# A change to a kernel

A Trainium2 kernel in raw Bass. Each change is traced through the code before it is run; then its result is given, and at the end why.

## The inputs

From the reference program:

~~~python
kernel_name = 'mk_gnn_preln_d4_gnn_r32_c6fd5d'
~~~

The reference program's inputs, by name, type and shape:

~~~text
x: float32 [3125, 64]
src: int32 [103125]
dst: int32 [103125]
edge_attr_64: float32 [103125, 64]
edge_attr_64_n2: float32 [103125, 64]
edge_type_8: int32 [103125]
edge_weight: float32 [103125]
L0_gnn_W_self: float32 [2, 64, 64]
L0_gnn_W_neigh: float32 [2, 64, 64]
L0_gnn_b_neigh: float32 [2, 64]
L1_gnn_a_mu0: float32 [64]
L1_gnn_a_ls0: float32 [64]
L1_gnn_a_mu1: float32 [64]
L1_gnn_a_ls1: float32 [64]
L1_gnn_W0: float32 [64, 64]
L1_gnn_b0: float32 [64]
L1_gnn_W1: float32 [64, 64]
L1_gnn_b1: float32 [64]
L2_gnn_W1l: float32 [64, 320]
L2_gnn_b1l: float32 [320]
L2_gnn_W1r: float32 [64, 320]
L2_gnn_b1r: float32 [320]
L2_gnn_att1: float32 [5, 64]
L2_gnn_bias1: float32 [64]
L2_gnn_W2l: float32 [64, 320]
L2_gnn_b2l: float32 [320]
L2_gnn_W2r: float32 [64, 320]
L2_gnn_b2r: float32 [320]
L2_gnn_att2: float32 [5, 64]
L2_gnn_bias2: float32 [64]
L2_gnn_Wfc: float32 [64, 64]
L2_gnn_bfc: float32 [64]
L3_gnn_W1: float32 [8, 64, 64]
L3_gnn_Q1: float32 [8, 64, 4]
L3_gnn_K1: float32 [8, 64, 4]
L3_gnn_b1: float32 [64]
L3_gnn_W2: float32 [8, 64, 64]
L3_gnn_Q2: float32 [8, 64, 4]
L3_gnn_K2: float32 [8, 64, 4]
L3_gnn_b2: float32 [64]
~~~

## The kernel

This version passes the check below. Parts that the changes do not touch are left out, as marked.

~~~python
import concourse.bass as bass
from concourse import mybir
from concourse.alu_op_type import AluOpType as ALU
from contextlib import ExitStack
F32 = mybir.dt.float32
BF16 = mybir.dt.bfloat16
I32 = mybir.dt.int32
ACT = mybir.ActivationFunctionType
AX = mybir.AxisListType.X
P = 128
N = 3125
E = 103125
D = 64
BN = 125
# ... lines 15 to 18 left out
NS = NT * P
# ... lines 20 to 22 left out
U = K * HALF
TURNS = NCH // U
# ... lines 25 to 30 left out
BANK = 512
R = 8
HA = 5
HR = 4
# ... lines 35 to 37 left out
SLOPE = 0.2
FAR = -1e30
SRC, SRC_TYPE, DLOC, WEIGHT, SRC_LO, SRC_HI, TYPE, SRC_FIFTH = range(8)
assert NCH * C >= E + NB * C and NCH % U == 0 and NS >= NCH
def build(nc, io, out):
    ctx = ExitStack()
    with ctx:
        phase = [0]
        def sb(name, shape, dt=F32, stack=ctx, side=None):
            return stack.enter_context(nc.sbuf_tensor(f"{name}_{phase[0]}", shape, dt, side=side))
        def pb(name, shape, dt=F32, stack=ctx):
            return stack.enter_context(nc.psum_tensor(f"{name}_{phase[0]}", shape, dt))
        def sem(name):
            return ctx.enter_context(nc.semaphore(name))
# ... lines 52 to 56 left out
        xl_table = nc.dram_tensor("xl_table", [N, HA * D + HA], F32, kind="Internal").ap()
# ... lines 58 to 60 left out
        stash_a = nc.dram_tensor("stash_a", [NG, P, HALF * (HA * D + HA)], F32, kind="Internal").ap()
# ... lines 62 to 71 left out
        att_bc = sb("att_bc", [P, 2, HA * D])
        w2 = sb("w2", [D + 1, 4, HA * D])
# ... lines 74 to 92 left out
        def link(ins):
            steps[0] += 1
            ins.then_inc(dve_step, 1)
            nc.vector.wait_ge(dve_step, steps[0])
# ... lines 97 to 117 left out
            def at(self, n):
                return self.base + self.credit + n
# ... lines 120 to 129 left out
        def norm(act, dve, part_of, st_tiles, scale=None):
# ... lines 131 to 139 left out
            link(v.tensor_tensor(cen[:, :, :], X[:, :, :], mean[:, :].unsqueeze(2).to_broadcast([BN, NB, D]), ALU.subtract))
# ... lines 141 to 147 left out
            for g in range(NB // NW):
                some = slice(NW * g, NW * (g + 1))
                v.scalar_tensor_tensor(H[:, some, :], cen[:, some, :], 0.0, var[:, some].unsqueeze(2).to_broadcast([BN, NW, D]),
# ... lines 151 to 158 left out
        with st:
# ... lines 160 to 199 left out
            ps_cnt = pb("ps_cnt", [P, BANK], F32, st)
            ps_row = pb("ps_row", [P, BANK], F32, st)
            ps_turn = pb("ps_turn", [P, 2, 2 * BANK], F32, st)
            with nc.Block() as block:
                @block.sync
                def _(sp):
# ... lines 206 to 217 left out
                    for n in range(2):
                        sp.dma_start(att_bc[:, n, :], io[f"L2_gnn_att{n + 1}"].rearrange("h f -> (h f)").partition_broadcast(P)).then_inc(s_x, 16)
# ... lines 220 to 245 left out
                def _(pool):
# ... lines 247 to 254 left out
                    for t in range(NT):
                        pool.indirect_dma_start(got[:, t, :, :].rearrange("p c a -> p (c a)"), None, meta,
                                                bass.IndirectOffsetOnAxis(e0i[:, t:t + 1], 0)).then_inc(s_got, 16)
# ... lines 258 to 289 left out
                def _(dve):
# ... lines 291 to 315 left out
                    link(v.tensor_tensor(cmp[:, :, :], cid[:, :].unsqueeze(2).to_broadcast([P, NT, NB]),
                                         cs[:, :].unsqueeze(1).to_broadcast([P, NT, NB]), ALU.is_ge))
                    link(v.tensor_reduce(be[:, 0, :], cmp[:, :, :], AX, ALU.add))
                    link(v.tensor_scalar(be[:, 0, :], be[:, 0, :], -1.0, None, ALU.add))
                    link(v.tensor_tensor(prod[:, :, :], cmp[:, :, :], dpad[:, :].unsqueeze(1).to_broadcast([P, NT, NB]), ALU.mult))
                    link(v.tensor_reduce(padc[:, :], prod[:, :, :], AX, ALU.add))
                    link(v.tensor_tensor(prod[:, :, :], cmp[:, :, :], nb[:, :].unsqueeze(1).to_broadcast([P, NT, NB]), ALU.mult))
# ... lines 323 to 328 left out
                    for b in range(PER, NB, PER):
                        link(v.tensor_scalar(later[:, :], be[:, 0, :], float(b), float(BANK - PER * (D + 1)), ALU.is_ge, ALU.mult))
# ... lines 331 to 425 left out
        chunk_done = Counted("chunks_done", U)
# ... lines 427 to 429 left out
        dest_made = Counted("dest_rows_made")
        z_made = Counted("z_made", 16)
# ... lines 432 to 438 left out
        def blocks_of(chunk, n, row=None, most=NB - 1):
            return nc.values_load_multi_w_load_instructions(
                (rows[0:1, 0, :] if row is None else row)[:, bass.ds(chunk, n)], engines=[mybir.EngineType.PE], min_val=0, max_val=most,
# ... lines 442 to 444 left out
        def chunks_free(engine, i, k):
            engine.wait_ge(chunk_done.sem, chunk_done.at((i - 1) * U + HALF * (k + 1)))
# ... lines 447 to 450 left out
        def keep_index(act, IDX, index, i, k):
            nc.scalar.activation(IDX[:, k, :], index[:, bass.ds(i * U + HALF * k, HALF)], ACT.Copy).then_inc(index_kept.sem, 1)
        def gather_loop(pool, G, width, table, IDX, free, count=HALF):
            with pool.Fori(0, TURNS) as i:
                for k in range(K):
# ... lines 456 to 459 left out
                    for q in range(count):
                        pool.indirect_dma_start(G[:, HALF * k + q, 0:width], None, table,
                                                bass.IndirectOffsetOnAxis(IDX[:, k, q:q + 1], 0)
                                                ).then_inc(gathered[k].sem, 16)
        def make_onehots(S, i, k, pos):
            return nc.vector.tensor_tensor(
                S[:, group_of(k), :], pos[:, 0:BN].unsqueeze(1).to_broadcast([P, HALF, BN]),
                dloc[:, bass.ds(i * U + HALF * k, HALF)].unsqueeze(2).to_broadcast([P, HALF, BN]), ALU.is_equal)
        def load_onehots(sp, S, i, k):
            sp.dma_start(S[:, group_of(k), :].rearrange("p c d -> p (c d)"),
                         onehots_dram[bass.ds(K * i + k, 1), :, :].rearrange("o p r -> (o p) r")).then_inc(onehots_in[k].sem, 16)
        def zero_sums(ps, zero, banks):
            for k in range(banks):
                nc.tensor.matmul(ps[:, k * BANK:(k + 1) * BANK], zero[:, 0:P], zero[:, :], start=True, stop=True)
        def sum_chunk(ps_sum, S, j, M, width, at):
            return nc.tensor.matmul(ps_sum[0:BN, bass.ds(at, width)], S[:, j, :], M,
# ... lines 476 to 487 left out
        def dense(cat, k, pieces, take, before=None, after=None, sp_program=None, between=None, act_between=None, also=None, slices=None):
            phase[0] += 1
            es = ExitStack()
            with es:
                catT = sb("catT", [P, 2, P], F32, es)
                ps_t = pb("ps_t", [P, 2, BANK], F32, es)
                ps_o = pb("ps_o", [P, 2, 2, BANK], F32, es)
# ... lines 495 to 558 left out
        def bcn(ap):
            return ap.unsqueeze(1).to_broadcast([BN, NB, D])
        def bcd(ap):
            return ap.unsqueeze(2).to_broadcast([BN, NB, D])
# ... lines 563 to 582 left out
        def load_low_row(sp, LR, i, k, fetch=FETCH):
            sp.wait_ge(low_made.sem, low_made.at(K * (i - 1) + k + 1))
            sp.dma_start(LR[0:BN, k, :], low_rows[bass.ds(K * i + k, 1), HALF - fetch:HALF, :].rearrange("o q c -> (o q c)").partition_broadcast(BN)
# ... lines 586 to 598 left out
        def make_low_onehots(dve, LR, OT, HI, ids, i, k, fetch=FETCH, fifths=None):
# ... lines 600 to 602 left out
            v.tensor_tensor(OT[0:BN, k, :, :, :], LR[0:BN, k, :].rearrange("p (g e) -> p g e", e=P).unsqueeze(2).to_broadcast([BN, fetch, FIVE, P]),
                            ids[0:BN, 0:FIVE].unsqueeze(1).unsqueeze(3).to_broadcast([BN, fetch, FIVE, P]), ALU.is_equal).then_inc(low_made.sem, 1)
            v.tensor_tensor(HI[:, k, :, :], pos[:, 0:FIVE].unsqueeze(1).to_broadcast([P, fetch, FIVE]),
                            (fifth_all if fifths is None else fifths)[:, bass.ds(i * U + HALF * k + HALF - fetch, fetch)].unsqueeze(2).to_broadcast([P, fetch, FIVE]),
                            ALU.is_equal).then_inc(high_made.sem, 1)
        def pick_rows(dve, HI, BR, ps_G, G, i, k, fetch=FETCH, rows_of=None):
# ... lines 609 to 611 left out
            if rows_of is None:
                chunks_free(dve, i, k)
                dest = G[:, HALF * k + HALF - fetch:HALF * (k + 1), :]
# ... lines 615 to 617 left out
            for g in range(fetch):
                dve.wait_ge(row_picked.sem, row_picked.at(fetch * n + g - 1))
                dve.wait_ge(bank_made.sem, bank_made.at(fetch * n + g + 1))
                v.tensor_tensor(BR[:, (fetch * k + g) % 2, :, :], ps_G[:, (fetch * k + g) % 2, 0:D * FIVE].rearrange("p (f b) -> p f b", b=FIVE),
                                HI[:, k, g, :].unsqueeze(1).to_broadcast([P, D, FIVE]), ALU.mult).then_inc(bank_picked.sem, 1)
# ... lines 623 to 632 left out
        def weighted_sums(CAT, inv_deg, has, hist):
            phase[0] += 1
            es = ExitStack()
            with es:
                IDX = sb("index", [P, K, HALF], I32, es)
                W = sb("weights", [P, K, HALF], F32, es)
                G = sb("gathered_rows", [P, U, D], F32, es)
                M = sb("messages", [P, U, D + 1], F32, es)
                S = sb("onehots", [P, U, BN], F32, es)
                if hist:
                    Lo = sb("onehots_low", [P, U, BN], BF16, es)
                    Hi = sb("onehots_high", [P, U, NB], BF16, es)
                else:
                    SN = sb("onehots_narrow", [P, U, BN], BF16, es)
                    ST = sb("onehots_turned", [P, U, P], BF16, es)
                zero = sb("zero_bank", [P, BANK], F32, es)
# ... lines 649 to 655 left out
                ps_G = pb("ps_G", [P, 2, BANK], F32, es)
                ps_sum = pb("ps_sum", [P, 4 * BANK], F32, es)
                ps_hist = pb("ps_hist", [P, BANK], F32, es) if hist else None
                ids = pb("ps_ids", [P, BANK], F32, es)
                ps_pos = ids[:, FIVE:FIVE + P]
                ps_T = pb("ps_T", [P, HALF, P], BF16, es) if not hist else None
                ready, finished, placed = (once(x) for x in ("set_up", "loop_over", "places_loaded"))
                with nc.Block() as block:
# ... lines 664 to 675 left out
                    def _(pool):
                        gather_loop(pool, G, D, node_table, IDX, chunks_free, HALF - FETCH)
                    @block.scalar
                    def _(act):
                        for k in range(K):
                            keep_index(act, IDX, src_all, 0, k)
                        with act.Fori(0, TURNS) as i:
                            for k in range(K):
                                n = K * i + k
                                if hist:
                                    act.wait_ge(onehot_made.sem, onehot_made.at(n + 1))
                                    act.dma_start(onehots_dram[bass.ds(n, 1), :, :].rearrange("o p r -> (o p) r"),
                                                  S[:, group_of(k), :].rearrange("p c d -> p (c d)")).then_inc(stashed[k].sem, 16)
                                else:
# ... lines 690 to 695 left out
                                    act.dma_start(turned_dram[bass.ds(n, 1), :, :].rearrange("o p r -> (o p) r"),
                                                  ST[0:BN, group_of(k), :].rearrange("p c s -> p (c s)")).then_inc(stashed[k].sem, 16)
                                nc.scalar.activation(W[:, k, :], weight_all[:, bass.ds(i * U + HALF * k, HALF)], ACT.Copy).then_inc(weights_kept.sem, 1)
# ... lines 699 to 701 left out
                                for q in range(HALF):
                                    last = nc.scalar.activation(M[:, HALF * k + q, 0:D], G[:, HALF * k + q, :], ACT.Copy,
# ... lines 704 to 707 left out
                    def _(dve):
# ... lines 709 to 716 left out
                        pick_rows(dve, HI, BR, ps_G, G, 0, 0)
                        def turn(i, last_turn):
                            for k in range(K):
                                if hist:
                                    chunks_free(dve, i, k)
                                    dve.wait_ge(stashed[k].sem, stashed[k].at(16 * i))
                                    for tile, field, w in ((Lo, low_all, BN), (Hi, high_all, NB)):
                                        v.tensor_tensor(tile[:, group_of(k), :],
                                                        ps_pos[:, 0:w].unsqueeze(1).to_broadcast([P, HALF, w]),
                                                        field[:, bass.ds(i * U + HALF * k, HALF)].unsqueeze(2).to_broadcast([P, HALF, w]), ALU.is_equal)
# ... lines 727 to 729 left out
                                if not (last_turn and k == K - 1):
                                    pick_rows(dve, HI, BR, ps_G, G, i, k + 1)
# ... lines 732 to 736 left out
                        banks = [(slice(b, min(b + PER, NB)), ps_sum[0:BN, b // PER * BANK:b // PER * BANK + (min(b + PER, NB) - b) * (D + 1)]
# ... lines 738 to 747 left out
                        for some, ps in banks:
                            last = v.tensor_tensor(CAT[:, some, D:2 * D], ps[:, :, 0:D],
                                                   inv_deg[:, some].unsqueeze(2).to_broadcast([BN, ps.shape[1], D]), ALU.mult)
                        link(last)
                    @block.tensor
                    def _(pe):
# ... lines 754 to 762 left out
                        def turn(i, last_turn):
                            for k in range(K):
                                n = K * i + k
                                if k % 2 == 0:
                                    at = blocks_of(i * U + HALF * k, PAIR, places[0:1, :], (NB - 1) * (D + 1) + (NB - 1) // PER * (BANK - PER * (D + 1)))
# ... lines 768 to 792 left out
                        else:
                            nc.tensor.matmul(ps_sum[:, 3 * BANK + 3 * P:4 * BANK], zero[:, 0:P], zero[:, 0:P], start=False, stop=True,
# ... lines 795 to 804 left out
        def attribute_sums(AGG, attr, mu, spread, norm_in):
            phase[0] += 1
            es = ExitStack()
            with es:
                IDX = sb("index", [P, K, HALF], I32, es)
                G = sb("gathered_rows", [P, U, D], F32, es)
                A = sb("attributes", [P, U, D], F32, es)
                M = sb("messages", [P, U, D], F32, es)
                S = sb("onehots", [P, U, BN], F32, es)
                zero = sb("zero_bank", [P, BANK], F32, es)
# ... lines 815 to 820 left out
                ps_G = pb("ps_G", [P, 2, BANK], F32, es)
                ps_sum = pb("ps_sum", [P, 4 * BANK], F32, es)
                ps_A = pb("ps_A", [P, HALF, D], F32, es)
                ps_c = pb("ps_c", [P, BANK], F32, es)
                ids = ps_c[:, 2 * D:2 * D + FIVE]
                ready, finished = (once(x) for x in ("set_up", "loop_over"))
                with nc.Block() as block:
                    def load_attributes(queue, engine, i, k, q):
                        first = nc.values_load_multi_w_load_instructions(
                            rows[0:1, 1, bass.ds(i * U + HALF * k + q, 4)], engines=[engine],
                            min_val=0, max_val=E - 1, skip_runtime_bounds_check_because="clipped to E - 1")[1]
                        for r in range(4):
                            queue.dma_start(A[:, HALF * k + q + r, :], attr[bass.ds(first[r], C), :]).then_inc(attr_loaded[k].sem, 16)
# ... lines 834 to 850 left out
                    def _(pool):
                        gather_loop(pool, G, D, node_table, IDX, chunks_free, HALF - FETCH)
                    @block.vector
                    def _(dve):
# ... lines 855 to 862 left out
                        pick_rows(dve, HI, BR, ps_G, G, 0, 0)
                        def turn(i, last_turn):
                            for k in range(K):
                                n = K * i + k
                                dve.wait_ge(attr_loaded[k].sem, attr_loaded[k].at(16 * HALF * (i + 1)))
                                v.tensor_tensor(A[:, group_of(k), :], A[:, group_of(k), :], ps_c[:, 0:D].unsqueeze(1).to_broadcast([P, HALF, D]),
# ... lines 869 to 871 left out
                                v.tensor_tensor(ps_A[:, :, :], A[:, group_of(k), :], ps_c[:, D:2 * D].unsqueeze(1).to_broadcast([P, HALF, D]),
# ... lines 873 to 876 left out
                                v.tensor_tensor(M[:, group_of(k), :], G[:, group_of(k), :], ps_A[:, :, :], ALU.mult).then_inc(msg_made.sem, 1)
                                if not (last_turn and k >= K - 2):
                                    make_low_onehots(dve, LR, OT, HI, ids, i, k + 2)
                                if not (last_turn and k == K - 1):
                                    pick_rows(dve, HI, BR, ps_G, G, i, k + 1)
# ... lines 882 to 887 left out
                    def _(pe):
# ... lines 889 to 894 left out
                        def turn(i, last_turn):
                            for k in range(K):
                                n = K * i + k
                                if k % 2 == 0:
                                    at = blocks_of(i * U + HALF * k, PAIR)
# ... lines 900 to 909 left out
                        nc.tensor.matmul(ps_sum[:, 3 * BANK + 3 * P:4 * BANK], zero[:, 0:P], zero[:, 0:P], start=False, stop=True,
# ... lines 911 to 941 left out
        with ls:
# ... lines 943 to 947 left out
            for l in range(2):
# ... lines 949 to 952 left out
                def between(dve, b):
                    ready_rows(dve, b, lambda some: nc.vector.scalar_tensor_tensor(
                        H[:, some, :], H[:, some, :], 0.0, norm_of[:, 0, some].unsqueeze(2).to_broadcast([BN, NW, D]), ALU.max, ALU.mult))
# ... lines 956 to 977 left out
        row_masks_dram = nc.dram_tensor("row_masks", [HA, 6 * NS], F32, kind="Internal").ap()
        PEN_L, PEN_R, CONT, LAST = range(4)
        ROW_L, ROW_R, ROW_C, LINK_L, LINK_R, LINK_C = range(6)
        def segments_phase():
            phase[0] += 1
            es = ExitStack()
            with es:
                masks = sb("masks", [P, 4, NT, C], F32, until_stored, "right")
                row_m = sb("row_masks", [HA, 6, NS], F32, until_stored, "right")
                ends = sb("ends", [P, 2, NT, HA], F32, es)
                ends_r = sb("ends_r", [HA, 2, NS], F32, es)
                single = sb("single", [HA, NS], F32, es)
                link_n = sb("link_n", [HA, NS], F32, es)
                ps_r = pb("ps_r", [P, 2, 2 * BANK], F32, es)
                ps_c = pb("ps_c", [P, BANK], F32, es)
                ps_w = pb("ps_w", [P, BANK], F32, es)
                ends_made, ends_turned, links_made, links_turned, masks_made, masks_stored, products = (once(x) for x in (
                    "ends_made", "ends_turned", "links_made", "links_turned", "masks_made", "masks_stored", "weight_products"))
                with nc.Block() as block:
                    @block.vector
                    def _(dve):
                        v = nc.vector
                        link(v.tensor_copy(ends[:, 0, :, :], key[:, :, 0].unsqueeze(2).to_broadcast([P, NT, HA])))
                        v.tensor_copy(ends[:, 1, :, :], key[:, :, C - 1].unsqueeze(2).to_broadcast([P, NT, HA])).then_inc(ends_made, 1)
# ... lines 1002 to 1008 left out
                        link(v.tensor_copy(ends_r[:, :, :], ps_r[0:HA, :, 0:NS]))
# ... lines 1010 to 1022 left out
                        link(v.tensor_scalar(masks[:, LAST, :, C - 1], ps_c[:, 0:NT * HA].rearrange("p (t h) -> p t h", h=HA)[:, :, 0],
# ... lines 1024 to 1028 left out
                    def _(pe):
                        pe.wait_ge(ends_made, 1)
                        for k in range(2):
                            for t in range(NT):
                                last = nc.tensor.transpose(ps_r[0:HA, k, t * P:(t + 1) * P], ends[:, k, t, :], ident[:, :])
# ... lines 1034 to 1041 left out
                        for t in range(NT):
                            last = nc.tensor.transpose(ps_c[:, t * HA:(t + 1) * HA], link_n[:, t * P:(t + 1) * P], ident[0:HA, 0:HA])
# ... lines 1044 to 1070 left out
        def softmax_phase(SCORE, heads, leaky, with_self, masks, last_at=None):
            phase[0] += 1
            es = ExitStack()
            with es:
                row_m = sb("row_masks", [HA, 6, NS], F32, es)
# ... lines 1076 to 1082 left out
                ps_t = pb("ps_t", [P, 2, 2 * BANK], F32, es)
                ps_r = pb("ps_r", [P, 2 * BANK], F32, es)
                ps_c = pb("ps_c", [P, BANK], F32, es)
# ... lines 1086 to 1092 left out
                with nc.Block() as block:
# ... lines 1094 to 1098 left out
                    def _(pe):
                        for n in range(len(fields)):
                            if n >= 2:
                                pe.wait_ge(sm_copied_in.sem, sm_copied_in.at(n - 1))
                            for t in range(NT):
                                last = nc.tensor.transpose(ps_t[:, n % 2, t * P:(t + 1) * P], SCORE[:, t * P:(t + 1) * P, n], ident[:, :])
# ... lines 1105 to 1128 left out
                    def _(act):
# ... lines 1130 to 1146 left out
                        for n, (place, _, _) in enumerate(leaving):
                            act.wait_ge(sm_turned_out.sem, sm_turned_out.at(n + 1))
                            nc.scalar.activation(last_at[:, :] if place is None else SCORE[:, :, place], ps_t[:, n % 2, 0:NS], ACT.Copy
                                                 ).then_inc(sm_copied_out.sem, 1)
                    @block.vector
                    def _(dve):
# ... lines 1153 to 1193 left out
                        for h in range(heads):
                            dve.wait_ge(sm_copied_in.sem, sm_copied_in.at(h + 1))
                            if leaky:
                                link(v.scalar_tensor_tensor(A[:, h, :], A[:, h, :], SLOPE, A[:, h, :], ALU.mult, ALU.max))
# ... lines 1198 to 1227 left out
                if with_self:
                    sm_own_exp.over(1)
                    for c in (sm_all_made, sm_log_made, sm_seed_made, sm_own_made):
                        c.over(heads)
                sm_out_made.over(heads)
                for c in (sm_turned_in, sm_copied_in):
                    c.over(len(fields))
                for c in (sm_turned_out, sm_copied_out):
                    c.over(len(leaving))
                sm_exp_asked.over(2 if with_self else heads)
                if with_self:
                    sm_exp_made.over(1)
                for c in (sm_ends_made, sm_ends_turned, sm_carry_made, sm_carry_turned):
                    c.over(len(rounds))
        mult_made = Counted("products_made")
        act_multiplied = Counted("products_of_scalar")
        last_added = Counted("last_heads_added")
        folded = Counted("heads_folded")
        own_copied = Counted("own_shares_copied")
        shares_kept = Counted("shares_kept")
        reduced = Counted("scores_reduced")
        rows_turned = Counted("fetched_rows_turned", 1)
        rows_kept = Counted("turned_rows_kept", 1)
        typed_made = Counted("rows_by_type_made", 1)
        typed_picked = Counted("rows_by_type_picked", 1)
        row_typed = Counted("rows_of_type_made", 1)
        scored = Counted("scores_kept", 4)
        def load_turned(sp, ST, i, k):
            sp.dma_start(ST[0:BN, group_of(k), :].rearrange("p c s -> p (c s)"),
                         turned_dram[bass.ds(K * i + k, 1), :, :].rearrange("o p r -> (o p) r")).then_inc(loaded[k].sem, 16)
        def stash_group(queue, G, width, stash, i, k):
            queue.wait_ge(gathered[k].sem, gathered[k].at(16 * HALF * (i + 1)))
            queue.sem_inc(sp_seen if width > 2 * D else act_seen, 1)
            queue.dma_start(stash[bass.ds(K * i + k, 1), :, :].rearrange("o p r -> (o p) r"),
                            G[:, group_of(k), 0:width].rearrange("p c f -> p (c f)")).then_inc(stashed[k].sem, 16)
        def pair_scores(SCORE, XR, l, masks):
            phase[0] += 1
            FA = HA * D
            GW = FA + HA
            PW = FA + 2 * HA
            QD = 4
            QT = U // QD
            PT = U // 2
            ZB = 4
            es = ExitStack()
            with es:
                IDX = sb("index", [P, K, HALF], I32, es)
                G = sb("gathered_rows", [P, U, GW], F32, es)
                ST = sb("onehots_turned", [P, U, P], BF16, es)
                WIDE = U // 2
# ... lines 1278 to 1285 stand in the diff
                        def turn(i, last_turn):
                            for k in range(K):
                                stash_group(sp, G, GW, stash_a, i, k)
                                if last_turn and k >= K // 2:
                                    continue
                                ahead, slot = i + (k + K // 2) // K, (k + K // 2) % K
                                sp.wait_ge(z_made.sem, z_made.at(4 * (K * i + k - 1)))
                                sp.sem_inc(sp_seen, 1)
                                load_turned(sp, ST, ahead, slot)
                        for k in range(K // 2):
                            load_turned(sp, ST, 0, k)
                        load_masks(sp, masks)
                        with sp.Fori(0, TURNS - 1) as i:
                            turn(i, False)
                        turn(TURNS - 1, True)
                        for k in range(K):
                            sp.wait_ge(stashed[k].sem, stashed[k].at(16 * TURNS))
                    @block.gpsimd
                    def _(pool):
                        def added_and_stashed(pool, i, k):
                            pool.wait_ge(z_made.sem, z_made.at(4 * (K * (i - 1) + k + 1)))
                            pool.sem_inc(pool_seen, 1)
                            pool.wait_ge(stashed[k].sem, stashed[k].at(16 * i))
                        gather_loop(pool, G, GW, xl_table, IDX, added_and_stashed)
                    @block.tensor
                    def _(pe):
                        for c in (z_made, self_kept, scored, *stashed):
                            nc.tensor.nop().then_inc(c.sem, c.credit)
                        with pe.Fori(0, TURNS) as i:
                            for m in range(PT):
                                n = PT * i + m
# ... lines 1317 to 1327 stand in the diff
                    def _(act):
                        for k in range(K):
                            keep_index(act, IDX, src_all, 0, k)
                        def widen(i, m):
                            i, m = i + m // PT, m % PT
                            j = 2 * m
                            if m % 4 == 0:
                                act.wait_ge(loaded[m // 4].sem, loaded[m // 4].at(16 * i + 16))
                            nc.scalar.activation(SW[0:BN, j % WIDE:j % WIDE + 2, :], ST[0:BN, j:j + 2, :], ACT.Copy).then_inc(widened.sem, 1)
# ... lines 1337 to 1343 stand in the diff
                                if m % 4 == 3:
                                    act.wait_ge(gathered[m // 4].sem, gathered[m // 4].at(16 * HALF * (i + 1)))
                                    keep_index(act, IDX, src_all, i + 1, m // 4)
                        for m in range(4):
                            widen(0, m)
                        with act.Fori(0, TURNS - 1) as i:
                            turn(i, False)
                        turn(TURNS - 1, True)
                    @block.vector
                    def _(dve):
                        v = nc.vector
                        def add(i, p):
                            i, p = i + p // QT, p % QT
                            n = QT * i + p
                            if p % 2 == 0:
                                dve.wait_ge(gathered[p // 2].sem, gathered[p // 2].at(16 * HALF * (i + 1)))
                            dve.wait_ge(scored.sem, scored.at(n + 1 - ZB))
# ... lines 1361 to 1372 stand in the diff
                        def score(i, p):
                            dve.wait_ge(reduced.sem, reduced.at(QT * i + p + 1))
                            v.tensor_tensor(SCORE[:, bass.ds(i * U + QD * p, QD), 0:HA], RED[:, p % 2, :, :], Z[:, p % ZB, :, FA:GW], ALU.add).then_inc(scored.sem, 1)
                        def turn(i, last_turn):
                            for p in range(QT):
                                if not (last_turn and p >= QT - 2):
                                    add(i, p + 2)
                                reduce(i, p)
# ... lines 1381 to 1387 stand in the diff
                        weigh(0, 0)
                        with dve.Fori(0, TURNS - 1) as i:
                            turn(i, False)
                        turn(TURNS - 1, True)
                for c in (*loaded, *stashed):
                    c.over(16 * TURNS)
                for c in gathered:
                    c.over(16 * HALF * TURNS)
                for c in (dest_made, z_made, self_kept, widened):
                    c.over(NCH // 2)
                index_kept.over(GROUPS + K)
                for c in (mult_made, reduced, scored):
                    c.over(NCH // QD)
        def relation_scores(SCORE, XQ, src_type, types, fifths, l, masks):
            phase[0] += 1
            FR = D + HR
            ONE = 1
            LAST_J = HALF - ONE
            es = ExitStack()
            with es:
                IDX = sb("index", [P, K, HALF], I32, es)
                G = sb("gathered_rows", [P, U, FR], F32, es)
                ST = sb("onehots_turned", [P, U, P], BF16, es)
                T1 = sb("onehots_type", [P, K, HALF, 3 * R], F32, es)
                PQ = sb("picked", [P, K, HALF, 3 * R, HR], F32, es)
                thrice = sb("types_thrice", [P, 3 * R], F32, es)
                RED = sb("query_scores", [P, K, HALF, HR], F32, es)
                LR = sb("low_rows", [P, K, P], F32, es)
                OT = sb("low_onehots", [P, K, ONE, FIVE, P], BF16, es)
                HI = sb("fifth_onehots", [P, K, ONE, FIVE], F32, es)
                HP = sb("table_parts", [BN, 3, FIVE, D, FIVE], BF16, es)
                rest = sb("table_rest", [BN, FIVE, D, FIVE], F32, es)
                BR = sb("rows_by_feature", [P, 2, D, FIVE], F32, es)
                XF = sb("fetched_rows", [P, 2, D], F32, es)
                XT = sb("fetched_turned", [D, 2, P], F32, es)
                WB = sb("rows_by_type", [P, FR, R], F32, es)
                QH = HALF // 2
                QW = 3 * R * HR
                ps_Q = pb("ps_Q", [P, 2, BANK], F32, es)
                ps_G = pb("ps_G", [P, 2, BANK], F32, es)
                ps_W = pb("ps_W", [P, 2 * BANK], F32, es)
                ps_X = pb("ps_X", [P, BANK], F32, es)
                ids = pb("ps_ids", [P, BANK], F32, es)
                by_type = w3[0:D, l, :, :].rearrange("i r f -> i f r")
                keys_by_type = wkq[0:D, l, 0, :, :].rearrange("i r h -> i h r")
                with nc.Block() as block:
                    @block.sync
                    def _(sp):
                        def turn(i, last_turn):
                            for k in range(K):
# ... lines 1438 to 1450 left out
                    def _(pool):
                        gather_loop(pool, G, FR, rel_table, IDX, rows_free, LAST_J)
                    @block.tensor
                    def _(pe):
# ... lines 1455 to 1469 left out
                        def turn(i, last_turn):
                            for k in range(K):
                                n = K * i + k
                                if k % 2 == 0:
                                    at = blocks_of(i * U + HALF * k, PAIR)
                                pe.wait_ge(loaded[k].sem, loaded[k].at(16 * i + 16))
                                pe.wait_ge(mult_made.sem, mult_made.at(n))
                                for q in range(HALF):
                                    j = HALF * k + q
                                    last = nc.tensor.matmul(ps_Q[:, q // QH, q % QH * QW:(q % QH + 1) * QW], ST[0:BN, j, :],
                                                            XQ[:, bass.ds(at[j % PAIR] * QW, QW)], start=True, stop=True)
                                last.then_inc(dest_made.sem, 1)
# ... lines 1482 to 1500 left out
                    def _(act):
# ... lines 1502 to 1507 left out
                        def turn(i, last_turn):
                            for k in range(K):
# ... lines 1510 to 1514 left out
                                act.dma_start(stash_r[bass.ds(K * i + k, 1), :, :].rearrange("o p r -> (o p) r"),
                                              G[:, group_of(k), :].rearrange("p c f -> p (c f)")).then_inc(stashed[k].sem, 16)
# ... lines 1517 to 1527 left out
                    def _(dve):
                        v = nc.vector
                        def types_at(i, k):
                            i, k = i + k // K, k % K
                            v.tensor_tensor(T1[:, k, :, :], thrice[:, :].unsqueeze(1).to_broadcast([P, HALF, 3 * R]),
                                            types[:, bass.ds(i * U + HALF * k, HALF)].unsqueeze(2).to_broadcast([P, HALF, 3 * R]), ALU.is_equal).then_inc(leaky_made.sem, 1)
                        def pick_type(i, k):
# ... lines 1535 to 1539 left out
                            v.tensor_tensor(WB[:, :, :], ps_W[:, 0:FR * R].rearrange("p (f r) -> p f r", r=R),
                                            T1[:, k, LAST_J, 0:R].unsqueeze(1).to_broadcast([P, FR, R]), ALU.mult).then_inc(typed_picked.sem, 1)
# ... lines 1542 to 1544 left out
                            v.tensor_reduce(G[:, HALF * k + LAST_J, :], WB[:, :, :], AX, ALU.add).then_inc(row_typed.sem, 1)
# ... lines 1546 to 1549 left out
                        def turn(i, last_turn):
                            for k in range(K):
                                n = K * i + k
                                dve.wait_ge(leaky_made.sem, leaky_made.at(n + 1))
                                dve.wait_ge(dest_made.sem, dest_made.at(n + 1))
                                v.tensor_tensor(PQ[:, k, :, :, :].rearrange("p (b c) x h -> p b (c x) h", b=2),
                                                ps_Q[:, :, 0:QH * QW].rearrange("p b (x h) -> p b x h", h=HR),
                                                T1[:, k, :, :].rearrange("p (b c) x -> p b (c x)", b=2).unsqueeze(3).to_broadcast([P, 2, QH * 3 * R, HR]),
                                                ALU.mult).then_inc(mult_made.sem, 1)
                                dve.wait_ge(mult_made.sem, mult_made.at(n + 1))
# ... lines 1560 to 1570 left out
                                v.tensor_tensor(SCORE[:, bass.ds(i * U + HALF * k, HALF), :], RED[:, k, :, :],
                                                G[:, group_of(k), D:FR], ALU.add).then_inc(chunk_done.sem, HALF)
                        for c in (rows_turned, row_typed):
                            dve.sem_inc(c.sem, c.credit)
                        link(v.memset(SCORE[:, NCH:NS, :], 0.0))
                        link(v.tensor_copy(thrice[:, :].rearrange("p (s r) -> p s r", r=R), pos[:, 0:R].unsqueeze(1).to_broadcast([P, 3, R])))
# ... lines 1577 to 1593 left out
                for c in (dest_made, leaky_made, mult_made, reduced, rows_turned, rows_kept, typed_made, typed_picked, row_typed):
                    c.over(GROUPS)
                picks_over(ONE)
        def shared_sums(SUM, SCORE, heads, width, stash, with_self, last_load=None, last_at=None):
            phase[0] += 1
            out_w = D + heads
            HT = 4
# ... lines 1601 to 1603 left out
            with es:
                G = sb("kept_rows", [P, HT * HALF, width], F32, es)
# ... lines 1606 to 1611 left out
                zero = sb("zero_bank", [P, BANK], F32, es)
                ps_sum = pb("ps_sum", [P, 7 * BANK], F32, es)
                ready, finished = (once(x) for x in ("set_up", "loop_over"))
                with nc.Block() as block:
                    @block.sync
                    def _(sp):
                        def load_rows(i, h):
                            sp.dma_start(G[:, HALF * h:HALF * (h + 1), :].rearrange("p c f -> p (c f)"),
                                         stash[bass.ds(HT * i + h, 1), :, :].rearrange("o p r -> (o p) r")).then_inc(arrived[h].sem, 16)
                        def turn(i):
                            for h in range(HT):
                                if with_self:
                                    sp.wait_ge(mult_made.sem, mult_made.at(HT * i + h + 1))
# ... lines 1625 to 1643 left out
                    def _(dve):
                        v = nc.vector
                        v.memset(zero[:, :], 0.0).then_inc(ready, 1)
                        with dve.Fori(0, LT) as i:
                            for h in range(HT):
                                n = HT * i + h + 1
                                half = slice(HALF * h, HALF * (h + 1))
                                share = SCORE[:, bass.ds(HALF * (HT * i + h), HALF), :]
# ... lines 1652 to 1655 left out
                                if with_self:
                                    dve.wait_ge(msg_made.sem, msg_made.at(n - 2))
                                    v.tensor_tensor(PR[:, h % 2, :, 0:DH, :], G[:, half, 0:DH * D].rearrange("p c (h f) -> p c h f", f=D),
                                                    share[:, :, 0:DH].unsqueeze(3).to_broadcast([P, HALF, DH, D]), ALU.mult).then_inc(mult_made.sem, 1)
                                    v.tensor_tensor(M[:, half, D:out_w], share[:, :, heads:2 * heads],
                                                    last_at[:, bass.ds(HALF * (HT * i + h), HALF)].unsqueeze(2).to_broadcast([P, HALF, heads]),
                                                    ALU.mult).then_inc(own_copied.sem, 1)
                                    dve.wait_ge(act_multiplied.sem, act_multiplied.at(AO * n))
                                    dve.wait_ge(mult_made.sem, mult_made.at(n))
                                    v.tensor_tensor(PR[:, h % 2, :, 3, :], PR[:, h % 2, :, 3, :], PR[:, h % 2, :, 4, :], ALU.add).then_inc(last_added.sem, 1)
                                    dve.wait_ge(mult_made.sem, mult_made.at(n))
# ... lines 1667 to 1670 left out
                                else:
                                    v.tensor_scalar(M[:, half, D:out_w], share, 1.0, None, ALU.mult).then_inc(own_copied.sem, 1)
                                    v.tensor_tensor(M[:, half, 0:D].rearrange("p c (h f) -> p c h f", h=heads),
                                                    G[:, half, 0:D].rearrange("p c (h f) -> p c h f", h=heads),
                                                    share.unsqueeze(3).to_broadcast([P, HALF, heads, D // heads]), ALU.mult).then_inc(msg_made.sem, 1)
                        dve.wait_ge(finished, 1)
                        link(v.tensor_copy(SUM[:, :, :], sums(ps_sum, out_w)))
                    if with_self:
                        @block.scalar
                        def _(act):
                            with act.Fori(0, LT) as i:
                                for h in range(HT):
                                    act.wait_ge(msg_made.sem, msg_made.at(HT * i + h - 1))
                                    nc.scalar.activation(SH[:, h % 2, :, :], SCORE[:, bass.ds(HALF * (HT * i + h), HALF), DH:heads], ACT.Copy).then_inc(shares_kept.sem, 1)
                                    act.wait_ge(shares_kept.sem, shares_kept.at(HT * i + h + 1))
                                    act.wait_ge(arrived[h].sem, arrived[h].at(16 * i + 16))
                                    for q in range(HALF):
                                        for k in range(DH, heads):
                                            nc.scalar.activation(PR[:, h % 2, q, k, :], G[:, HALF * h + q, k * D:(k + 1) * D], ACT.Copy,
                                                                 scale=SH[:, h % 2, q, k - DH:k - DH + 1]).then_inc(act_multiplied.sem, 1)
                    @block.tensor
                    def _(pe):
# ... lines 1693 to 1710 left out
                        nc.tensor.matmul(ps_sum[:, 6 * BANK + 3 * P:7 * BANK], zero[:, 0:P], zero[:, 0:P], start=False, stop=True,
# ... lines 1712 to 1716 left out
                if with_self:
                    for c in (mult_made, last_added, folded, shares_kept):
# ... lines 1719 to 1729 left out
        for l in range(2):
            FA = HA * D
            GW = FA + HA
            PW = FA + 2 * HA
            ls = ExitStack()
            with ls:
                phase[0] += 1
                SCORE = sb("score", [P, NS, 2 * HA], F32, ls)
                LAST_AT = sb("last_at", [P, NS], F32, ls)
                xs = ExitStack()
                with xs:
                    XR = sb("xr", [BN, NB * PW], F32, xs)
                    XRv = XR[:, :].rearrange("p (b f) -> p b f", f=PW)
                    BG = 5
                    xt = ExitStack()
                    with xt:
                        XLg = sb("xl", [BN, 2, BG, GW], F32, xt)
                        TMP = sb("own_z", [BN, BG, GW], F32, xt)
                        own_red = sb("own_red", [BN, BG, HA], F32, xt)
                        att_l = sb("att_above", [BN, FA], F32, xt)
                        WA = sb("weights_att", [P, 2, GW], F32, xt)
                        xl_stored = once("xl_stored")
                        def before(dve):
                            v = nc.vector
                            link(v.tensor_scalar(att_l[:, :], att_bc[0:BN, l, :], 1.0 - SLOPE, None, ALU.mult))
                            link(v.memset(WA[:, :, :], 0.0))
                            for k in range(2):
                                link(v.tensor_copy(WA[0:D + 1, k, 0:FA], w2[:, 2 * l + k, :]))
                                link(v.tensor_tensor(TMP[0:D + 1, 0, 0:FA], WA[0:D + 1, k, 0:FA], att_bc[0:D + 1, l, :], ALU.mult))
                                link(v.tensor_reduce(WA[0:D + 1, k, FA:GW], TMP[0:D + 1, 0, 0:FA].rearrange("p (h f) -> p h f", f=D), AX, ALU.add))
                                link(v.tensor_scalar(WA[0:D + 1, k, FA:GW], WA[0:D + 1, k, FA:GW], SLOPE, None, ALU.mult))
                        def take(dve, b, ps):
# ... lines 1762 to 1764 left out
                            return nc.vector.tensor_copy(XLg[:, g % 2, b % BG, :], ps[:, 0, 0:GW])
                        def take_xr(act, b, ps_o):
                            for of in (b - 1, b) if b == NB - 1 else (b - 1,) if b > 0 else ():
                                act.wait_ge(multiplied_b.sem, multiplied_b.at(of + 1))
                                nc.scalar.activation(XRv[:, of, 0:GW], ps_o[0:BN, of % 2, 1, 0:GW], ACT.Copy).then_inc(xr_taken.sem, 1)
                        def between(dve, b):
# ... lines 1771 to 1777 left out
                            link(v.tensor_tensor(TMP[:, :, :], xl, xr[:, :, 0:GW], ALU.add))
                            link(v.scalar_tensor_tensor(TMP[:, :, 0:FA], TMP[:, :, 0:FA], 0.0, att_l[:, :].unsqueeze(1).to_broadcast([BN, BG, FA]), ALU.max, ALU.mult))
                            link(v.tensor_reduce(own_red[:, :, :], TMP[:, :, 0:FA].rearrange("p b (h f) -> p b h f", f=D), AX, ALU.add))
                            link(v.tensor_tensor(xr[:, :, GW:PW], own_red[:, :, :], TMP[:, :, FA:GW], ALU.add))
                        def store(sp, l=l):
                            if l == 0:
                                sp.wait_ge(masks_stored, 32)
                            for g in range(NB // BG):
# ... lines 1786 to 1788 left out
                                sp.dma_start(xl_table.rearrange("(p b) f -> p (b f)", p=BN)[:, g * BG * GW:(g + 1) * BG * GW],
# ... lines 1790 to 1800 left out
                    pair_scores(SCORE, XR, l, masks)
                softmax_phase(SCORE, HA, False, True, masks, LAST_AT)
                kept.close()
                hold = ExitStack()
                SUM = sb("sums", [BN, NB, D + HA], F32, hold, "right")
                XL = sb("xl_again", [BN, NB, GW], F32, hold, "right")
# ... lines 1807 to 1810 left out
                shared_sums(SUM, SCORE, HA, GW, stash_a, True, load_xl, LAST_AT)
                phase[0] += 1
                def own_rows(dve, g, SUM=SUM, XL=XL, lone=lone, xl_back=xl_back, l=l):
                    v = nc.vector
                    if g == 0:
                        link(v.tensor_scalar(lone[:, :], deg_in[:, :], 0.0, None, ALU.is_equal))
                        link(v.tensor_tensor(SUM[:, :, D:], SUM[:, :, D:], lone[:, :].unsqueeze(2).to_broadcast([BN, NB, HA]), ALU.add))
                        dve.wait_ge(xl_back, 16)
                    some = slice(NW * g, NW * (g + 1))
                    heads = XL[:, some, 0:FA].rearrange("p b (h f) -> p b h f", f=D)
                    link(v.tensor_tensor(heads, heads, SUM[:, some, D:].unsqueeze(3).to_broadcast([BN, NW, HA, D]), ALU.mult))
# ... lines 1822 to 1825 left out
                    link(v.scalar_tensor_tensor(heads[:, :, 0, :], heads[:, :, 0, :], 1.0 / HA,
                                                bc_n[:, 4 + l, :].unsqueeze(1).to_broadcast([BN, NW, D]), ALU.mult, ALU.add))
# ... lines 1828 to 1843 left out
        for l in range(2):
            FR = D + HR
            ls = ExitStack()
            with ls:
                phase[0] += 1
                SCORE = sb("score", [P, NS, HR], F32, ls)
                xs = ExitStack()
                with xs:
# ... lines 1852 to 1884 left out
                    relation_scores(SCORE, XQ, kept_types[:, 0, :], kept_types[:, 1, :].bitcast(F32), kept_types[:, 2, :].bitcast(F32), l, masks)
                softmax_phase(SCORE, HR, True, False, masks)
                kept.close()
                SUM = sb("sums", [BN, NB, D + HR], F32, ls)
                shared_sums(SUM, SCORE, HR, FR, stash_r, False)
                with nc.Block() as block:
                    @block.vector
                    def _(dve):
# ... lines 1893 to 1895 left out
                        link(v.tensor_tensor(H[:, :, :].rearrange("p b (h f) -> p b h f", h=HR), SUM[:, :, 0:D].rearrange("p b (h f) -> p b h f", h=HR),
                                             SUM[:, :, D:].unsqueeze(3).to_broadcast([BN, NB, HR, DR]), ALU.mult))
# ... lines 1898 to 1938 left out
~~~

## The check

Each version is built for the chip and then run in the instruction-level simulator with its race detector on. The run must end, and the outputs must be finite and agree with the reference within bounds. A version can fail by a data race, a semaphore race, a deadlock, NaN or inf, wrong values, a read of memory that it has not written, or a refusal by the build. The simulator fills memory that was never written with NaN and refuses most reads of bytes that still belong to an earlier tile. The race detector takes semaphore waits and drains, with what follows from them, as order. Queue order serves between TensorE's matmuls and transposes, except in the row-tile case below; on another engine it does not order a compute instruction's write after an earlier compute instruction's read, whatever the distance. It also counts as data races, when nothing orders them, two engines on one PSUM bank and 32-partition quadrant, reads included; two matmuls from different row tiles of one tiling mode into one bank and quadrant; and two Pool instructions in which different Q7 cores both read or both write the same 16 partitions, the cores being counted from each operand's start partition. A wait on an engine's compute instruction covers its earlier compute instructions. Most reads of SBUF or PSUM bytes last written under another tensor's name are refused, padding included.

## Change 1, to the kernel above

~~~diff
--- before.py
+++ after.py
@@ -1278,8 +1278,9 @@
                 SW = sb("onehots_wide", [P, WIDE, P], F32, es)
                 Z = sb("z", [P, ZB, QD, GW], F32, es)
                 RED = sb("scores_quad", [P, 2, QD, HA], F32, es)
-                ps_Z = pb("ps_Z", [P, 2, 2, BANK], F32, es)
-                ps_att = pb("ps_att", [P, BANK], F32, es)
+                ZP = 4
+                att_w = sb("attention_above", [P, FA], F32, es)
+                ps_Z = pb("ps_Z", [P, ZP, 2, BANK], F32, es)
                 with nc.Block() as block:
                     @block.sync
                     def _(sp):
@@ -1317,11 +1318,11 @@
                                 if m % 8 == 0:
                                     at = blocks_of(i * U + 2 * m, PAIR)
                                 pe.wait_ge(widened.sem, widened.at(n + 1))
-                                pe.wait_ge(z_made.sem, z_made.at(n - 1))
-                                pe.wait_ge(self_kept.sem, self_kept.at(n - 1))
+                                pe.wait_ge(z_made.sem, z_made.at(n + 1 - ZP))
+                                pe.wait_ge(self_kept.sem, self_kept.at(n + 1 - ZP))
                                 for q in range(2):
                                     j = 2 * m + q
-                                    last = nc.tensor.matmul(ps_Z[:, m % 2, q, 0:PW], SW[0:BN, j % WIDE, :],
+                                    last = nc.tensor.matmul(ps_Z[:, m % ZP, q, 0:PW], SW[0:BN, j % WIDE, :],
                                                             XR[:, bass.ds(at[j % PAIR] * PW, PW)], start=True, stop=True)
                                 last.then_inc(dest_made.sem, 1)
                     @block.scalar
@@ -1337,7 +1338,7 @@
                         def turn(i, last_turn):
                             for m in range(PT):
                                 act.wait_ge(dest_made.sem, dest_made.at(PT * i + m + 1))
-                                nc.scalar.activation(SCORE[:, bass.ds(i * U + 2 * m, 2), HA:2 * HA], ps_Z[:, m % 2, :, GW:PW],
+                                nc.scalar.activation(SCORE[:, bass.ds(i * U + 2 * m, 2), HA:2 * HA], ps_Z[:, m % ZP, :, GW:PW],
                                                      ACT.Copy).then_inc(self_kept.sem, 1)
                                 if not (last_turn and m >= PT - 4):
                                     widen(i, m + 4)
@@ -1361,12 +1362,12 @@
                             for e in range(2):
                                 j = QD * p + 2 * e
                                 dve.wait_ge(self_kept.sem, self_kept.at(2 * n + e + 1))
-                                v.tensor_tensor(Z[:, p % ZB, 2 * e:2 * e + 2, :], G[:, j:j + 2, :], ps_Z[:, e, :, 0:GW], ALU.add).then_inc(z_made.sem, 1)
+                                v.tensor_tensor(Z[:, p % ZB, 2 * e:2 * e + 2, :], G[:, j:j + 2, :], ps_Z[:, (2 * p + e) % ZP, :, 0:GW], ALU.add).then_inc(z_made.sem, 1)
                         def weigh(i, p):
                             i, p = i + p // QT, p % QT
                             z = Z[:, p % ZB, :, 0:FA]
                             dve.wait_ge(z_made.sem, z_made.at(2 * (QT * i + p + 1)))
-                            v.scalar_tensor_tensor(z, z, 0.0, ps_att[:, 0:FA].unsqueeze(1).to_broadcast([P, QD, FA]), ALU.max, ALU.mult).then_inc(mult_made.sem, 1)
+                            v.scalar_tensor_tensor(z, z, 0.0, att_w[:, 0:FA].unsqueeze(1).to_broadcast([P, QD, FA]), ALU.max, ALU.mult).then_inc(mult_made.sem, 1)
                         def reduce(i, p):
                             dve.wait_ge(mult_made.sem, mult_made.at(QT * i + p + 1))
                             v.tensor_reduce(RED[:, p % 2, :, :], Z[:, p % ZB, :, 0:FA].rearrange("p c (h f) -> p c h f", f=D), AX, ALU.add).then_inc(reduced.sem, 1)
@@ -1381,7 +1382,7 @@
                                 if not (last_turn and p == QT - 1):
                                     weigh(i, p + 1)
                                 score(i, p)
-                        link(v.tensor_scalar(ps_att[:, 0:FA], att_bc[:, l, :], 1.0 - SLOPE, None, ALU.mult))
+                        link(v.tensor_scalar(att_w[:, 0:FA], att_bc[:, l, :], 1.0 - SLOPE, None, ALU.mult))
                         link(v.memset(SCORE[:, NCH:NS, :], 0.0))
                         add(0, 0)
                         add(0, 1)
~~~

### Trace

1. The hunks.
- Hunk 1: removes PSUM `ps_att` [P, BANK], adds `ZP = 4`, adds SBUF `att_w` [P, FA] F32, and grows `ps_Z` from [P, 2, 2, BANK] to [P, 4, 2, BANK].
- Hunk 2 (TensorE): the waits on `z_made` and `self_kept` move from `at(n - 1)` to `at(n + 1 - ZP)` = `at(n - 3)`; the matmul output slot becomes `m % ZP`.
- Hunk 3 (ScalarE): the copy into `SCORE` reads slot `m % ZP`.
- Hunk 4 (VectorE): `add` reads slot `(2 * p + e) % ZP`; `weigh` takes `att_w` as its second input.
- Hunk 5 (VectorE): the set-up `tensor_scalar` writes `att_w`.

2. PSUM space. `ps_Z` is 4 × 2 × 512 × 4 B = 16384 B a partition, all 8 banks. The Trainium skill, "PSUM — Partial Sum Buffer", gives 8 banks of 2 KiB. With `ps_att` gone, `pair_scores` holds no other PSUM tensor. Is one live in an outer stack? `weighted_sums` with `hist` takes 2 + 4 + 1 + 1 = 8 banks, without `hist` 2 + 4 + 1 + 1 (`ps_T`, bf16) = 8, and `attribute_sums` takes 2 + 4 + 1 + 1 = 8. These phases fill PSUM before the loop over `l`, so nothing persistent was allocated then. Inside `for l in range(2)` every printed allocation is `sb`, and `dense` frees its PSUM with `es`. The fit is exact, 16384 of 16384 B.

3. SBUF space. `att_w` adds 320 × 4 = 1280 B a partition. `K`, `HALF`, `NT` and `NB` are in lines left out, so the total cannot be formed exactly. The waits imply HALF = 8 (`gathered[m // 4]`, four pairs a group), and `G` at U × 325 × 4 B is a large tile, so the headroom is unknown; the growth is small.

4. Credits. `at(n)` is `base + credit + n`. The lowest argument is now `at(-3)` at n = 0. `z_made = Counted("z_made", 16)`: TensorE first adds 16, so `at(-3)` is base + 13, met at once. The declaration of `self_kept` is left out. Since `at` includes the credit and TensorE adds exactly that credit first, the count is base + credit on entry, and any `at(≤0)` passes. A threshold below zero needs base + credit < 3; at l = 0 base may be 0, so a credit under 3 would give a negative value at n = 0. The credit is not printed; this stays a residual risk.

5. Slot agreement between engines. TensorE writes pair n = PT·i + m into slot m % 4. ScalarE reads slot m % 4 after `dest_made.at(PT * i + m + 1)`. VectorE in `add` has n = QT·i + p, waits `self_kept.at(2 * n + e + 1)`, that is pair 2·QT·i + 2p + e; with QT = U/4 and PT = U/2, 2·QT = PT, so m = 2p + e and the slot (2p + e) % 4 matches. p = 0: slots 0, 1; p = 1: slots 2, 3; p = 2: slots 0, 1. `p` is reduced modulo QT before use. At the turn boundary the reuse distance stays 4 only if PT % 4 = 0. `m % 8 == 0` with `2 * m` and PAIR, and `loaded[m // 4]`, give PT = 4K, a multiple of 4. So slot = n % 4 throughout.

6. Overwrite of a slot. Pair n overwrites what pair n − 4 left. Its readers are ScalarE's copy (increment number n − 3 of `self_kept`) and VectorE's add (increment number n − 3 of `z_made`, one per pair, `over(NCH // 2)`). TensorE waits for both `at(n - 3)`. n = 0..3: thresholds ≤ 0, fresh slots. n = 4: `at(1)`, pair 0 read by both engines. n = PT (first of turn 1): `at(PT - 3)`, pair PT − 4, slot 0. Last pair N: `at(N - 3)`, slot 3. Both readers are covered exactly.

7. Bank collisions. Slot s occupies banks 2s and 2s + 1. ScalarE reads after `dest_made`; VectorE reads the same banks after `self_kept.at(pair + 1)`, so the two reads are ordered; TensorE returns only after both (step 6). Each matmul writes 330 fp32 columns inside one bank with `start=True, stop=True`, so old bits play no part.

8. Does the looser wait expose `SW`? `widen(i, m + 4)` writes `SW[j % WIDE]` for pair n + 4, issued after `act.wait_ge(dest_made.at(n + 1))`. WIDE = U/2 rows holds U/4 pairs, so the slot was last read by pair n + 4 − U/4 ≤ n when U ≥ 16; `m % 8` gives PT ≥ 8, U ≥ 16. That wait is unchanged. TensorE still waits `widened.at(n + 1)` before reading. Closed by those two lines.

9. Does it expose `ST`? `load_turned` waits `z_made.at(4 * (K * i + k - 1))`. `z_made` follows `self_kept` of the same pair, which follows ScalarE's earlier `widen` reads in its queue, a wait on an instruction covering its earlier ones. This chain never ran through TensorE's changed waits. The slot loaded, (k + K/2) % K, was last widened K/2 groups before group k; the wait covers pairs through group k − 2 and widens three or four pairs beyond. The order comes from the same edges as before. `G` refills wait on `z_made` from the Pool queue, also independent of hunk 2.

10. `XR` and `SCORE`. `XR` is read only. ScalarE's writes to `SCORE[..., HA:2*HA]` cover chunks below NCH, VectorE's memset covers NCH:NS and `score` covers columns 0:HA: disjoint bytes, so ScalarE running further ahead meets nothing.

11. Semaphore waits on `z_made`. SP waits `at(4n − 4)`, Pool and VectorE wait at positive offsets. The credit of 16 comes from TensorE's nop, first in its queue; every later increment comes from VectorE in order, after `self_kept`, after `dest_made`, after TensorE. TensorE's own thresholds name a unique increment each. SP's low thresholds are followed by `sem_inc(sp_seen)` as before and are not altered.

12. Deadlock. Every changed wait is lowered by two; a lower threshold cannot create a cycle.

13. `att_w`. It is written whole, `[:, 0:FA]` on 128 partitions, under its own name, by `link(v.tensor_scalar(att_w...))`, and `link` waits on `dve_step` before `weigh(0, 0)`. The values equal those formerly in `ps_att`, fp32. The bytes may have belonged to a freed tile of the earlier phase, but the write precedes every read, and the block boundary separates phases.

14. Legality of `weigh`. Both tensor inputs are now in SBUF: `z` and `att_w` both start at partition 0. The Trainium skill, "VectorE: DVE Perf Modes", has the hang and the refusal only for inputs that start in different quadrants or partitions. The scalar is the immediate 0.0. The Trainium skill, "SBUF — State Buffer", says a VectorE instruction with two SBUF inputs contends for the shared port, by blocking, with a GpSimd instruction that reads SBUF; that can cost time, not correctness. The broadcast has step 0 in a free dimension.

15. Weighing. No fault follows from the printed lines. The riskiest new access is the matmul into `ps_Z[:, m % ZP, q, 0:PW]`, closed by `pe.wait_ge(z_made.sem, z_made.at(n + 1 - ZP))` and the matching `self_kept` wait. Residual risks are a refusal for SBUF space or a negative threshold on `self_kept`, both resting on omitted lines. The version is expected to pass.

Verdict before the run: it passes the check (chance of passing: 80 in 100).

### Result

The version passed the check. It also gave the right result on a Trainium2 chip.

## Why change 1 passed

A near version failed with a data race:

~~~text
PsumBankConflict: PSUM bank conflict (core 0): DVE READ(ps_Z_14) and the earlier Activation READ(ps_Z_14) both use PSUM bank 0, partitions 0-31, and nothing orders them: the earlier instruction is Activation instruction #3719 and engine DVE is only synchronized with Activation instructions through #3715.
Prior Instruction I-10075 : ACT Activation out=[dt.float32@score_12_set:R[Activation_tmp_10073][[8960, 128], [10, 2], [1, 5]]] in=[dt.float32@ps_Z_14_set+325:[[4096, 128], [512, 2], [1, 5]], 0, 1, 0] func=ActivationFunctionType.Copy  update:S[self_scores_kept]++1
[cut]
~~~

From that version to this one:

~~~diff
--- before.py
+++ after.py
@@ -1362,5 +1362,5 @@
                             for e in range(2):
                                 j = QD * p + 2 * e
-                                dve.wait_ge(dest_made.sem, dest_made.at(2 * n + e + 1))
+                                dve.wait_ge(self_kept.sem, self_kept.at(2 * n + e + 1))
                                 v.tensor_tensor(Z[:, p % ZB, 2 * e:2 * e + 2, :], G[:, j:j + 2, :], ps_Z[:, (2 * p + e) % ZP, :, 0:GW], ALU.add).then_inc(z_made.sem, 1)
                         def weigh(i, p):
~~~

The change turns `ps_Z` into four two-bank slots (4 × 2 × 512 × 4 B = 16384 B, all 8 banks), which fit because `ps_att` moved to SBUF. Each slot has one writer and two readers. TensorE's pair n overwrites pair n − 4, and `z_made.at(n + 1 - ZP)` and `self_kept.at(n + 1 - ZP)` name exactly that pair's two reads.

The weakest place is between the readers. ScalarE copies columns 325:330 (`GW:PW`) and VectorE adds columns 0:325 of the same banks. The Trainium skill, "PSUM — Partial Sum Buffer", states the rule: two engines on one bank and quadrant collide, reads against reads and disjoint columns included. `dve.wait_ge(self_kept.sem, self_kept.at(2 * n + e + 1))` puts VectorE's read after ScalarE's, and so after the matmul. This line stood unchanged in the earlier kernel and protected the same reads there.

The near version waited on `dest_made` instead, which orders VectorE after TensorE's matmul but not after ScalarE's copy of the same pair. Its message agrees with the skill page: I-10075 reads `ps_Z_14_set+325` and increments `self_scores_kept`, and VectorE is synchronized only through #3715, short of #3719. Bank 0 is slot 0. The VectorE instruction is cut, but the read in `add` is the only printed VectorE read of `ps_Z`.

The trace in hindsight. Steps 6 and 7 decided it; step 7 named the `self_kept` wait that the near version lacks.

Step 11, "Pool and VectorE wait at positive offsets", is false for Pool: at i = 0 the offset is 4(k + 1 − K), zero or negative. So step 4's "lowest argument", `at(-3)`, holds for TensorE's waits only: on `z_made`, SP's first wait is already `at(-4)`.

Step 9, "three or four pairs beyond": three, since `widen(i, m + 4)` follows the copy of pair m.

Steps 2, 3, 4, 5, 8 and 9 rested on left-out lines (`K`, `HALF`, outer allocations, the credit of `self_kept`); step 13 assumed that block boundaries order phases. The pass settles PSUM and SBUF space and the `at(-3)` threshold.

To carry over. When a PSUM ring in which ScalarE and VectorE read the same bank and quadrant is deepened, check that the writer's reuse waits cover both readers of the pair one ring back, and that one read is ordered after the other, even where their columns are disjoint.
